# Larger chunks and loads, with the sign operand written in place over the input ring and a rewritten load and count planner

A Trainium2 kernel in raw Bass, reviewed for correctness before it was run.

## The reference

~~~python
import numpy as np
import jax
import jax.numpy as jnp
def _softmax(x, axis=-1):
    return jax.nn.softmax(x, axis=axis)
def _gelu(x):
    return jax.nn.gelu(x, approximate=True)
def _silu(x):
    return jax.nn.silu(x)
def _sigmoid(x):
    return jax.nn.sigmoid(x)
def _layernorm(x, axis=-1, eps=1e-05):
    m = jnp.mean(x, axis=axis, keepdims=True)
    v = jnp.var(x, axis=axis, keepdims=True)
    return (x - m) / jnp.sqrt(v + eps)
def _scatter_add(tgt, idx, src, axis=0):
    return tgt.at[idx].add(src)
def _segment_sum(src, seg, n):
    return jax.ops.segment_sum(src, seg, n)
kernel_name = 'mk_rec_standalone_d1_rec_r8_ec5f32'
def setup_inputs(seed: int=0):
    np.random.seed(seed)
    _w = jnp.asarray
    def _rec_inputs():
        import jax
        import jax.numpy as jnp
        _rk = jax.random.key(seed)
        r_x0 = jax.random.bernoulli(jax.random.fold_in(_rk, 1), 1e-05, (1024, 12500)).astype(jnp.float32)
        r_x1 = jax.random.bernoulli(jax.random.fold_in(_rk, 2), 2e-05, (1024, 6250)).astype(jnp.float32)
        r_x2 = jax.random.bernoulli(jax.random.fold_in(_rk, 3), 5e-05, (1024, 2500)).astype(jnp.float32)
        r_x3 = jax.random.bernoulli(jax.random.fold_in(_rk, 4), 0.0001, (1024, 1250)).astype(jnp.float32)
        r_x4 = jax.random.bernoulli(jax.random.fold_in(_rk, 5), 0.0002, (1024, 625)).astype(jnp.float32)
        r_x5 = jax.random.bernoulli(jax.random.fold_in(_rk, 6), 0.0005, (1024, 250)).astype(jnp.float32)
        r_x6 = jax.random.bernoulli(jax.random.fold_in(_rk, 7), 0.001, (1024, 1000)).astype(jnp.float32)
        r_x7 = jax.random.bernoulli(jax.random.fold_in(_rk, 8), 0.002, (1024, 500)).astype(jnp.float32)
        r_x8 = jax.random.bernoulli(jax.random.fold_in(_rk, 9), 0.005, (1024, 200)).astype(jnp.float32)
        r_x9 = jax.random.bernoulli(jax.random.fold_in(_rk, 10), 0.01, (1024, 100)).astype(jnp.float32)
        return (r_x0, r_x1, r_x2, r_x3, r_x4, r_x5, r_x6, r_x7, r_x8, r_x9)
    r_x0, r_x1, r_x2, r_x3, r_x4, r_x5, r_x6, r_x7, r_x8, r_x9 = _rec_inputs()
    def _L0_rec_setup():
        import jax, jax.numpy as jnp
        import numpy as np
        VOCABS = [12500, 6250, 2500, 1250, 625, 250, 1000, 500, 200, 100]
        BATCH = 1024
        EMB_DIM = 64
        key = jax.random.key(seed)
        inp = {}
        for i, v in enumerate(VOCABS):
            key, k_idx, k_w = jax.random.split(key, 3)
            idx = jax.random.randint(k_idx, (BATCH,), 0, v)
            inp[f'x{i}'] = jax.nn.one_hot(idx, v, dtype=jnp.float32)
            inp[f'w{i}'] = jax.random.normal(k_w, (v, EMB_DIM), dtype=jnp.float32) * 0.05
        return inp
    _L0_rec_all = _L0_rec_setup()
    _L0_rec_in = {k: v for k, v in _L0_rec_all.items() if k in ('w0', 'w1', 'w2', 'w3', 'w4', 'w5', 'w6', 'w7', 'w8', 'w9')}
    del _L0_rec_all
    return {'r_x0': r_x0, 'r_x1': r_x1, 'r_x2': r_x2, 'r_x3': r_x3, 'r_x4': r_x4, 'r_x5': r_x5, 'r_x6': r_x6, 'r_x7': r_x7, 'r_x8': r_x8, 'r_x9': r_x9, 'L0_rec_w0': _L0_rec_in['w0'], 'L0_rec_w1': _L0_rec_in['w1'], 'L0_rec_w2': _L0_rec_in['w2'], 'L0_rec_w3': _L0_rec_in['w3'], 'L0_rec_w4': _L0_rec_in['w4'], 'L0_rec_w5': _L0_rec_in['w5'], 'L0_rec_w6': _L0_rec_in['w6'], 'L0_rec_w7': _L0_rec_in['w7'], 'L0_rec_w8': _L0_rec_in['w8'], 'L0_rec_w9': _L0_rec_in['w9']}
def reference(r_x0, r_x1, r_x2, r_x3, r_x4, r_x5, r_x6, r_x7, r_x8, r_x9, L0_rec_w0, L0_rec_w1, L0_rec_w2, L0_rec_w3, L0_rec_w4, L0_rec_w5, L0_rec_w6, L0_rec_w7, L0_rec_w8, L0_rec_w9):
    import jax
    import jax.numpy as jnp
    def _L0_rec_ref(x0, x1, x2, x3, x4, x5, x6, x7, x8, x9, w0, w1, w2, w3, w4, w5, w6, w7, w8, w9):
        import jax, jax.numpy as jnp
        import numpy as np
        VOCABS = [12500, 6250, 2500, 1250, 625, 250, 1000, 500, 200, 100]
        BATCH = 1024
        EMB_DIM = 64
        xs = [x0, x1, x2, x3, x4, x5, x6, x7, x8, x9]
        ws = [w0, w1, w2, w3, w4, w5, w6, w7, w8, w9]
        embs = [jnp.dot(x, w) for x, w in zip(xs, ws)]
        emb_sum = embs[0]
        q_emb = jnp.dot(xs[0] ** 2, ws[0] ** 2)
        for i in range(1, len(xs)):
            emb_sum = emb_sum + embs[i]
            q_emb = q_emb + jnp.dot(xs[i] ** 2, ws[i] ** 2)
        fm_ans = 0.5 * (emb_sum ** 2 - q_emb)
        return jnp.concatenate([fm_ans] + embs, axis=-1)
    y = _L0_rec_ref(r_x0, r_x1, r_x2, r_x3, r_x4, r_x5, r_x6, r_x7, r_x8, r_x9, L0_rec_w0, L0_rec_w1, L0_rec_w2, L0_rec_w3, L0_rec_w4, L0_rec_w5, L0_rec_w6, L0_rec_w7, L0_rec_w8, L0_rec_w9)
    return y
_drawn_inputs = setup_inputs
def setup_inputs(seed=0):
    import zlib
    import numpy as np
    out = dict(_drawn_inputs(seed))
    spreads = {}
    factors = {}
    for name, (base, spread) in spreads.items():
        noise = np.random.default_rng([zlib.crc32(name.encode()), seed]).standard_normal(out[name].shape)
        drawn = base * np.exp(spread * noise) if base else spread * noise
        out[name] = jnp.asarray(drawn.astype(out[name].dtype))
    for name, factor in factors.items():
        out[name] = (out[name] * factor).astype(out[name].dtype)
    return out
~~~

## The kernel before

This version passed the check below.

~~~python
from contextlib import ExitStack
import concourse.bass as bass
from concourse import mybir
ALU = mybir.AluOpType
ACT = mybir.ActivationFunctionType
F32 = mybir.dt.float32
F32R = mybir.dt.float32r
U32 = mybir.dt.uint32
U8 = mybir.dt.uint8
BF16 = mybir.dt.bfloat16
I32 = mybir.dt.int32
P = 128
D = 64
BATCH = 1024
NB = BATCH // P
HALF = BATCH // 2
VOCABS = [12500, 6250, 2500, 1250, 625, 250, 1000, 500, 200, 100]
NT = len(VOCABS)
TILES = [-(-v // P) for v in VOCABS]
TAIL = [-(-(v - P * (tiles - 1)) // 16) * 16 if tiles > 1 else P for v, tiles in zip(VOCABS, TILES)]
H = "halves"
FULL = [2, 2, 2, 2]
ORDER = [
    (8, [[1, 1]]),
    (9, [[1]]),
    (5, [[1, 1]]),
    (4, [[2, 2, 1]]),
    (7, [[2, 1, 1]]),
    (3, [[2, 2, 2], [2, 1, 1]]),
    (1, [FULL] * 6 + [[1]]),
    (6, [[2, 2, 2, 1, 1]]),
    (0, [FULL] * 12 + [[1, 1]]),
    (2, [FULL, [2, 1, 1, 1, 1], [1, 1, 1, 1, H]]),
]
LAST = ORDER[-1][0]
CHUNK = max(FULL)
GROUP = sum(FULL)
LOAD = 4
RING = 20
LANDS = 16
SETS = 5
WHOLES = 3
PAIRS = 4
AHEAD = 3
COPY_AFTER, TURN_AFTER, TAKE_AFTER = 1, 2, 4
PROBE = 1.0 + 2.0 ** -20
class Chunk:
    def __init__(self, k, table, tile, n, at, half=None):
        self.k, self.table, self.tile, self.n, self.at = k, table, tile, n, at
        self.halves = (0, 1) if half is None else (half,)
        self.first, self.width = (half or 0) * HALF, len(self.halves) * HALF
        self.tail = tile + n == TILES[table]
        self.group = self.count = None
class Load:
    def __init__(self, i, table, tile, n, first, width, at):
        self.i, self.table, self.tile, self.n, self.at = i, table, tile, n, at
        self.first, self.width, self.length = first, width, n * width
        self.tail = tile + n == TILES[table]
        self.land, self.turn = i % LANDS, i // LANDS
class Count:
    def __init__(self, c, loads, chunks):
        self.c, self.loads, self.chunks = c, loads, chunks
        self.at, self.length = loads[0].at, sum(load.length for load in loads)
        for chunk in chunks:
            chunk.count = self
class Group:
    def __init__(self, g, place, table, tile, sizes, k):
        self.g, self.place, self.table, self.tile = g, place, table, tile
        self.whole, self.pair = g % WHOLES, g % PAIRS
        self.chunks, at = [], 0
        for n in sizes:
            if n == H:
                n = 2
                for half in range(2):
                    self.chunks.append(Chunk(k + len(self.chunks), table, tile + at, 1, at, half))
            else:
                self.chunks.append(Chunk(k + len(self.chunks), table, tile + at, n, at))
            at += n
        for chunk in self.chunks:
            chunk.group = self
        self.tiles, self.end = at, k + len(self.chunks)
        self.before = P - TAIL[table] if tile + at == TILES[table] > 1 else 0
        self.loads = 1 + (self.tiles > 1) + 1 if self.before else 1
def plan():
    groups, k = [], 0
    for n, (table, lists) in enumerate(ORDER):
        tile = 0
        for sizes in lists:
            groups.append(Group(len(groups), n, table, tile, sizes, k))
            k, tile = groups[-1].end, tile + groups[-1].tiles
        assert tile == TILES[table] and lists[-1][-1] == (H if table == LAST else 1)
    return groups
GROUPS = plan()
CHUNKS = [chunk for group in GROUPS for chunk in group.chunks]
NGROUPS, NCHUNKS = len(GROUPS), len(CHUNKS)
def plan_counts():
    lists = []
    for group in GROUPS:
        joined = []
        for chunk in group.chunks:
            most = 2 if group.table == LAST else LOAD
            if joined and (chunk.tail or sum(c.n for c in joined) + chunk.n > most or
                           len(chunk.halves) < len(joined[0].halves)):
                lists.append(joined)
                joined = []
            joined.append(chunk)
        lists.append(joined)
    loads, counts, at = [], [], 0
    for chunks in lists:
        one = chunks[0]
        if len(one.halves) == 1:
            parts = [(one.tile, 1), (one.tile + 1, 1)]
        elif one.table == LAST:
            parts = [(chunk.tile, chunk.n) for chunk in chunks]
        else:
            parts = [(one.tile, sum(chunk.n for chunk in chunks))]
        length = sum(n for _, n in parts) * BATCH
        at = 0 if at + length > RING * BATCH else at
        own = []
        for first in range(0, BATCH, one.width):
            for i, (tile, n) in enumerate(parts):
                here = at + first + sum(m for _, m in parts[:i]) * BATCH
                own.append(Load(len(loads) + len(own), one.table, tile, n, first, one.width, here))
        at += length
        counts.append(Count(len(counts), own, chunks))
        place = own[0].at
        for chunk in chunks:
            chunk.place, place = place, place + chunk.n * chunk.width
            chunk.load = max((load for load in own if load.at < place), key=lambda load: load.at)
        for load in own:
            load.count = counts[-1]
        loads += own
    counts[-1].loads.sort(key=lambda load: load.at)
    for load in loads:
        had = [other.count for other in loads[:load.i] if other.land == load.land or
               other.at < load.at + load.length and load.at < other.at + other.length]
        load.free = max([count.c + 1 for count in had] + [0])
    return loads, counts
LOADS, COUNTS = plan_counts()
FINAL = COUNTS.pop()
NCOUNTS = len(COUNTS)
BEGIN = [min(g.chunks[0].k for g in GROUPS if g.place == n) for n in range(NT)]
END = [max(g.end for g in GROUPS if g.place == n) for n in range(NT)]
W_LOADS = [sum(other.loads for other in GROUPS[:group.g + 1] if other.whole == group.whole)
           for group in GROUPS]
FLAG_MAX = P * sum(TILES) * BATCH
def due(k, after):
    return [n for n in range(NT - 1) if min(END[n] - 1 + after, NCHUNKS - 1) == k]
def rec_kernel(nc, xs, ws, out):
    x_dram = [x[0:P * (n - 1)].rearrange("(p t) b -> p (t b)", p=P) if n > 1 else None
              for n, x in zip(TILES, xs)]
    x_end = [x[max(P * (n - 2) + rows, 0):P * (n - 1) + rows] for n, rows, x in zip(TILES, TAIL, xs)]
    w_dram = [w.rearrange("(p t) d -> p (t d)", p=P) for w in ws]
    with ExitStack() as ctx:
        def sb(name, shape, dt):
            return ctx.enter_context(nc.sbuf_tensor(name, shape, dt))
        def sem(name):
            return ctx.enter_context(nc.semaphore(name))
        sums = ctx.enter_context(nc.psum_tensor("sums", [P, NB, 512], F32))
        x_ring = sb("x_ring", [P, RING * BATCH], F32)
        is_set = [sb(f"is_set{i}", [P, CHUNK * BATCH], F32R) for i in range(SETS)]
        is_one = [sb(f"is_one{i}", [P, LOAD * BATCH], U8) for i in range(2)]
        one_counts = sb("one_counts", [P, NCOUNTS], F32)
        set_counts = sb("set_counts", [P, NCHUNKS + 1], F32)
        one_sum = sb("one_sum", [P, 1], F32)
        set_sum = sb("set_sum", [P, 1], F32)
        odd_sum = sb("odd_sum", [P, 1], F32)
        inexact = sb("inexact", [P, 1], F32)
        minus_ones = sb("minus_ones", [P, 1], BF16)
        flag_sum = sb("flag_sum", [1, 1], F32)
        odd_flag = sb("odd_flag", [1, 1], I32)
        ones = sb("ones", [P, 1], F32)
        identity = sb("identity", [P, P], F32)
        probe = sb("probe", [P, 1], F32)
        probe_high = sb("probe_high", [P, 1], F32R)
        whole = [sb(f"whole{i}", [P, 2, GROUP, D], F32) for i in range(WHOLES)]
        high = [sb(f"high{i}", [P, GROUP, 2 * D], F32R) for i in range(PAIRS)]
        low = [sb(f"low{i}", [P, GROUP, 2 * D], F32R) for i in range(PAIRS)]
        turned = [sb(f"turned{i}", [P, BATCH], F32) for i in range(2)]
        total = sb("total", [P, BATCH], F32)
        weight = sb("weight", [P, 1], F32)
        results = sb("results", [P, NT + 1, NB, D], F32)
        w_landed = [sem(f"w_landed{i}") for i in range(WHOLES)]
        x_landed = [sem(f"x_landed{s}") for s in range(LANDS)]
        x_multiplied = sem("x_multiplied")
        ones_counted = sem("ones_counted")
        set_counted = sem("set_counted")
        squared = sem("squared")
        high_ready = sem("high_ready")
        probe_ready = sem("probe_ready")
        parts_ready = sem("parts_ready")
        constants = sem("constants")
        unit_ready = sem("unit_ready")
        sums_copied = sem("sums_copied")
        sums_turned = sem("sums_turned")
        emb_copied = sem("emb_copied")
        added = sem("added")
        total_turned = sem("total_turned")
        total_weighted = sem("total_weighted")
        squared_sum = sem("squared_sum")
        fm_ready = sem("fm_ready")
        sums_counted = sem("sums_counted")
        pieces_ready = sem("pieces_ready")
        half_multiplied = sem("half_multiplied")
        masked = sem("masked")
        flag_added = sem("flag_added")
        odd_summed = sem("odd_summed")
        flag_ready = sem("flag_ready")
        stored = sem("stored")
        gx_landed = sem("gx_landed")
        gw_landed = sem("gw_landed")
        gz_landed = sem("gz_landed")
        gx_ready = sem("gx_ready")
        g_multiplied = sem("g_multiplied")
        g_added = sem("g_added")
        g_chain = sem("g_chain")
        g_done = sem("g_done")
        block = ctx.enter_context(nc.Block())
        def in_ring(at, length):
            return x_ring[:, at:at + length]
        def upper(words):
            return words.bitcast(BF16).rearrange("p (e h) -> p e h", h=2)[:, :, 1]
        def part_of(group, part):
            return part[group.pair][:, 0:group.tiles, :].rearrange("p t (m d) -> p m t d", m=2)
        def summing(n, half):
            return 2 * (n % 2) + half
        def turning(n):
            return sums[:, 4 + n % 2, :].rearrange("p (b d) -> p b d", d=D)
        turned_total = sums[:, 6:8, :].rearrange("p a (b m d) -> p (a b) m d", m=2, d=D)
        last_ones = is_one[NCOUNTS % 2][:, :].bitcast(BF16)
        flag_terms = turned[(NT - 1) % 2][0:1, 0:HALF]
        pieces = results[:, 0, :, :].rearrange("p b d -> p (b d)")[:, 0:6 * D].rearrange(
            "p (i e) -> p i e", i=3)
        halves = (slice(0, NB // 2), slice(NB // 2, NB))
        half_squared = turned[NT % 2][:, 0:NB * D].rearrange("p (b d) -> p b d", d=D)
        g_total = in_ring(2 * BATCH, 2 * NB * D).rearrange("p (b m d) -> p b m d", m=2, d=D)
        g_weights = in_ring(4 * BATCH, 2 * D).rearrange("p (m d) -> p m d", m=2)
        @block.sync
        def _(sp):
            free = 0
            for load in LOADS:
                if load.free > free:
                    free = load.free
                    sp.wait_ge(ones_counted, free)
                    sp.wait_ge(set_counted, COUNTS[free - 1].chunks[-1].k + 1)
                at = load.tile * BATCH + load.first
                sp.dma_start(in_ring(load.at, load.length),
                             x_end[load.table][:, load.first:load.first + load.width] if load.tail else
                             x_dram[load.table][:, at:at + load.length]
                             ).then_inc(x_landed[load.land], 16)
            for n, (t, _) in enumerate(ORDER[:-1]):
                sp.wait_ge(emb_copied, n + 1)
                sp.dma_start(out[t + 1], results[:, t + 1, :, :]).then_inc(stored, 16)
            for half, blocks in enumerate(halves):
                sp.wait_ge(fm_ready, half + 1)
                sp.dma_start(out[0][:, blocks, :], results[:, 0, blocks, :]).then_inc(stored, 16)
            sp.wait_ge(flag_ready, 1)
            odd = sp.value_load(odd_flag[0:1, 0:1], min_val=0, max_val=FLAG_MAX)
            sp.wait_ge(stored, 16 * (NT + 2))
            with sp.If(odd != 0):
                base = zeros = 0
                for t in range(NT):
                    end, rows = TILES[t] - 1, TAIL[t]
                    if end:
                        with sp.Fori(0, end) as i:
                            sp.wait_ge(g_multiplied, base + i + 1)
                            sp.dma_start(in_ring(0, BATCH), x_dram[t][:, bass.ds(i * BATCH, BATCH)]
                                         ).then_inc(gx_landed, 16)
                            sp.dma_start(g_weights[:, 0, :], w_dram[t][:, bass.ds(i * D, D)]
                                         ).then_inc(gw_landed, 16)
                    sp.wait_ge(g_multiplied, base + end + 1)
                    sp.dma_start(in_ring(0, BATCH), x_end[t]).then_inc(gx_landed, 16)
                    w_end, before = w_dram[t][:, end * D:TILES[t] * D], P - rows if end else 0
                    if before:
                        sp.dma_start(g_weights[0:before, 0, :], w_end[rows:P]).then_inc(gz_landed, 16)
                        zeros += 1
                        sp.wait_ge(gz_landed, 16 * zeros)
                    sp.dma_start(g_weights[before:P, 0, :], w_end[0:P - before]).then_inc(gw_landed, 16)
                    base += TILES[t]
                sp.wait_ge(g_done, 1)
                for n in range(NT + 1):
                    sp.dma_start(out[n], results[:, n, :, :]).then_inc(stored, 16)
                sp.wait_ge(stored, 16 * (NT + 2) + 16 * (NT + 1))
        @block.scalar
        def _(act):
            def load_w(group):
                if group.g >= WHOLES:
                    act.wait_ge(parts_ready, group.g - WHOLES + 1)
                at, w, landed = group.tile * D, w_dram[group.table], w_landed[group.whole]
                straight = group.tiles - 1 if group.before else group.tiles
                if straight:
                    act.dma_start(whole[group.whole][:, 0, 0:straight, :], w[:, at:at + straight * D]
                                  ).then_inc(landed, 16)
                if group.before:
                    before, rows = group.before, P - group.before
                    end = whole[group.whole][:, 0, straight, :]
                    w_end = w[:, at + straight * D:at + group.tiles * D]
                    act.dma_start(end[before:P], w_end[0:rows]).then_inc(landed, 16)
                    act.dma_start(end[0:before], w_end[rows:P]).then_inc(landed, 16)
            def square(group):
                act.wait_ge(w_landed[group.whole], 16 * W_LOADS[group.g])
                w = whole[group.whole][:, :, 0:group.tiles, :]
                nc.scalar.activation(w[:, 1], w[:, 0], ACT.Square).then_inc(squared, 1)
            def count_set(chunk):
                act.wait_ge(x_landed[chunk.load.land], 16 * (chunk.load.turn + 1))
                if chunk.k >= SETS:
                    act.wait_ge(x_multiplied, chunk.k - SETS + 1)
                length = chunk.n * chunk.width
                nc.scalar.activation(
                    is_set[chunk.k % SETS][:, 0:length], in_ring(chunk.place, length).bitcast(U32),
                    ACT.Sign, accum_out=set_counts[:, chunk.k:chunk.k + 1]).then_inc(set_counted, 1)
            def copy_sums(n):
                act.wait_ge(x_multiplied, END[n])
                if n >= 2:
                    act.wait_ge(sums_turned, n - 1)
                    act.wait_ge(added, n - 1)
                at = summing(n, 0)
                nc.scalar.activation(turned[n % 2][:, :].rearrange("p (a b) -> p a b", a=2),
                                     sums[:, at:at + 2, :], ACT.Copy).then_inc(sums_copied, 1)
            def copy_emb(n, t):
                act.wait_ge(sums_turned, n + 1)
                nc.scalar.activation(results[:, t + 1, :, :], turning(n), ACT.Copy
                                     ).then_inc(emb_copied, 1)
            for group in GROUPS[:AHEAD]:
                load_w(group)
            act.wait_ge(constants, 8)
            for group in GROUPS[:AHEAD - 1]:
                square(group)
            for group in GROUPS:
                for c, chunk in enumerate(group.chunks):
                    count_set(chunk)
                    if c == min(1, len(group.chunks) - 1):
                        if group.g + AHEAD < NGROUPS:
                            load_w(GROUPS[group.g + AHEAD])
                    if c == min(2, len(group.chunks) - 1) and group.g + AHEAD - 1 < NGROUPS:
                        square(GROUPS[group.g + AHEAD - 1])
                    for n in due(chunk.k, COPY_AFTER):
                        copy_sums(n)
                    for n in due(chunk.k, TAKE_AFTER):
                        copy_emb(n, ORDER[n][0])
            for load in FINAL.loads[2:]:
                act.wait_ge(x_landed[load.land], 16 * (load.turn + 1))
            act.wait_ge(x_multiplied, NCHUNKS - SETS + 1)
            nc.scalar.activation(is_set[NCHUNKS % SETS][:, 0:BATCH],
                                 in_ring(FINAL.at + BATCH, BATCH).bitcast(U32), ACT.Sign,
                                 accum_out=set_counts[:, NCHUNKS:]).then_inc(set_counted, 1)
            n = NT - 1
            act.wait_ge(sums_turned, n)
            for half, blocks in enumerate(halves):
                act.wait_ge(added, n + half + 1)
                nc.scalar.activation(turned[n % 2][:, half * HALF:(half + 1) * HALF],
                                     sums[:, summing(n, half), :], ACT.Copy).then_inc(sums_copied, 1)
                act.wait_ge(total_turned, half + 1)
                nc.scalar.activation(half_squared[:, blocks, :], turned_total[:, blocks, 0, :], ACT.Square,
                                     scale=0.5).then_inc(squared_sum, 1)
            act.wait_ge(sums_turned, NT)
            nc.scalar.activation(results[:, LAST + 1, :, :], turning(n), ACT.Copy).then_inc(emb_copied, 1)
            act.wait_ge(emb_copied, NT)
            act.dma_start(out[LAST + 1], results[:, LAST + 1, :, :]).then_inc(stored, 16)
            act.wait_ge(odd_summed, 1)
            nc.scalar.activation(flag_terms, sums[0:1, summing(NT - 2, 0), :], ACT.Copy,
                                 accum_out=flag_sum[:, :]).then_inc(flag_added, 1)
            act.wait_ge(flag_added, 1)
            nc.scalar.activation(odd_flag[:, :], flag_sum[:, :], ACT.Copy).then_inc(flag_ready, 1)
        @block.gpsimd
        def _(pool):
            pool.wait_ge(constants, 8)
            nc.gpsimd.affine_select(identity[:, :], identity[:, :], [[-1, P]], ALU.is_equal, 0.0, base=0,
                                    channel_multiplier=1).then_inc(unit_ready, 1)
            nc.gpsimd.tensor_copy(probe_high[:, :], probe[:, :]).then_inc(probe_ready, 1)
            def weigh():
                pool.wait_ge(added, NT - 1)
                nc.gpsimd.tensor_scalar(total[:, :], total[:, :], weight[:, 0:1], None, ALU.mult
                                        ).then_inc(total_weighted, 1)
            adds_after = {}
            for n in range(NT - 1):
                ready = min(END[n] - 1 + COPY_AFTER, NCHUNKS - 1)
                at = min(CHUNKS[ready].group.g + AHEAD - 1, NGROUPS - 1)
                adds_after[at] = adds_after.get(at, []) + [n]
            for group in GROUPS:
                g = group.g
                w, first = whole[group.whole][:, :, 0:group.tiles, :], part_of(group, high)
                pool.wait_ge(squared, g + 1)
                if g >= PAIRS:
                    pool.wait_ge(x_multiplied, GROUPS[g - PAIRS].end)
                if g == NGROUPS - 1:
                    nc.gpsimd.tensor_copy(pieces[:, 0, :].rearrange("p (m d) -> p m d", m=2),
                                          whole[group.whole][:, :, group.tiles - 1, :]
                                          ).then_inc(pieces_ready, 1)
                nc.gpsimd.tensor_copy(first, w).then_inc(high_ready, 1)
                pool.wait_ge(high_ready, g + 1)
                nc.gpsimd.tensor_tensor(part_of(group, low), w, first.bitcast(F32),
                                        ALU.subtract).then_inc(parts_ready, 1)
                if g == NGROUPS - 1:
                    for i in range(2):
                        pool.wait_ge(pieces_ready, i + 1)
                        nc.gpsimd.tensor_tensor(pieces[:, i + 1, :], pieces[:, i, :], upper(pieces[:, i, :]),
                                                ALU.subtract).then_inc(pieces_ready, 1)
                for n in adds_after.get(g, []):
                    pool.wait_ge(sums_copied, n + 1)
                    if n:
                        pool.wait_ge(added, n)
                        nc.gpsimd.tensor_tensor(total[:, :], total[:, :], turned[n % 2][:, :], ALU.add
                                                ).then_inc(added, 1)
                    else:
                        nc.gpsimd.tensor_copy(total[:, :], turned[n % 2][:, :]).then_inc(added, 1)
            weigh()
            for half in range(2):
                for load in FINAL.loads[2 * half:2 * half + 2]:
                    pool.wait_ge(x_landed[load.land], 16 * (load.turn + 1))
                pool.wait_ge(ones_counted, NCOUNTS - 1)
                nc.gpsimd.tensor_scalar(last_ones[:, half * BATCH:(half + 1) * BATCH],
                                        in_ring(FINAL.at + half * BATCH, BATCH), 1.0, None, ALU.is_equal
                                        ).then_inc(masked, 1)
        @block.tensor
        def _(pe):
            def multiply(chunk):
                group, n = chunk.group, chunk.group.place
                pe.wait_ge(set_counted, chunk.k + 1)
                if chunk.k == BEGIN[n] and n >= 2:
                    pe.wait_ge(sums_copied, n - 1)
                x = is_set[chunk.k % SETS]
                for t in range(chunk.n):
                    for part in (low, high):
                        w = part[group.pair][:, chunk.at + t, :]
                        first = chunk.k == BEGIN[n] and t == 0 and part is low
                        for half in chunk.halves:
                            at = t * chunk.width + half * HALF - chunk.first
                            last = nc.tensor.matmul(sums[:, summing(n, half), :], w,
                                                    x[:, at:at + HALF], start=first, stop=False,
                                                    skip_group_check=True)
                last.then_inc(x_multiplied, 1)
            def multiply_last(half):
                load = FINAL.loads[2 + half]
                pe.wait_ge(x_landed[load.land], 16 * (load.turn + 1))
                pe.wait_ge(pieces_ready, 3)
                for i in range(3):
                    last = nc.tensor.matmul(sums[:, summing(NT - 1, half), :], upper(pieces[:, i, :]),
                                            upper(in_ring(load.at, HALF)), start=False, stop=False,
                                            skip_group_check=True)
                return last
            def turn(n, blocks):
                for b in range(blocks.start, blocks.stop):
                    last = nc.tensor.transpose(turning(n)[:, b, :], turned[n % 2][0:D, b * P:(b + 1) * P],
                                               identity[0:D, 0:D])
                return last
            pe.wait_ge(constants, 8)
            pe.wait_ge(unit_ready, 1)
            for group in GROUPS:
                pe.wait_ge(parts_ready, group.g + 1)
                for chunk in group.chunks:
                    if chunk.k == NCHUNKS - 1:
                        multiply_last(0).then_inc(half_multiplied, 1)
                        multiply_last(1)
                    multiply(chunk)
                    for n in due(chunk.k, TURN_AFTER):
                        pe.wait_ge(sums_copied, n + 1)
                        if n >= 2:
                            pe.wait_ge(emb_copied, n - 1)
                        turn(n, slice(0, NB)).then_inc(sums_turned, 1)
            n = NT - 1
            for half, blocks in enumerate(halves):
                pe.wait_ge(added, n + half + 1)
                for b in range(blocks.start, blocks.stop):
                    last = nc.tensor.transpose(turned_total[:, b, :, :], total[:, b * P:(b + 1) * P],
                                               identity[:, :])
                last.then_inc(total_turned, 1)
            pe.wait_ge(emb_copied, n - 1)
            for half, blocks in enumerate(halves):
                pe.wait_ge(sums_copied, n + half + 1)
                last = turn(n, blocks)
            last.then_inc(sums_turned, 1)
            flag = sums[0:1, summing(NT - 2, 0), :]
            for i in range(4):
                pe.wait_ge(masked, i // 2 + 1)
                nc.tensor.matmul(flag, minus_ones[:, :], last_ones[:, i * HALF:(i + 1) * HALF], start=i == 0,
                                 stop=False, skip_group_check=True)
            pe.wait_ge(sums_counted, 4)
            nc.tensor.matmul(flag[:, 0:1], inexact[:, :], ones[:, 0:1], start=False, stop=False,
                             skip_group_check=True)
            nc.tensor.matmul(flag[:, 0:1], odd_sum[:, :], ones[:, 0:1], start=False, stop=True,
                             skip_group_check=True).then_inc(odd_summed, 1)
            pe.wait_ge(flag_ready, 1)
            odd = pe.value_load(odd_flag[0:1, 0:1], min_val=0, max_val=FLAG_MAX)
            with pe.If(odd != 0):
                with pe.Fori(0, sum(TILES)) as i:
                    pe.wait_ge(gx_landed, 16 * (i + 1))
                    pe.wait_ge(gw_landed, 16 * (i + 1))
                    pe.wait_ge(gx_ready, 2 * (i + 1))
                    for b in range(NB):
                        block_b = slice(b * P, (b + 1) * P)
                        nc.tensor.matmul(sums[:, b, 0:D], in_ring(0, BATCH)[:, block_b],
                                         g_weights[:, 0, :], start=True, stop=True,
                                         skip_group_check=True)
                        last = nc.tensor.matmul(sums[:, b, D:2 * D], in_ring(BATCH, BATCH)[:, block_b],
                                                g_weights[:, 1, :], start=False, stop=True,
                                                skip_group_check=True)
                    last.then_inc(g_multiplied, 1)
        @block.vector
        def _(dve):
            nc.vector.memset(ones[:, :], 1.0).then_inc(constants, 1)
            nc.vector.memset(identity[:, :], 1.0).then_inc(constants, 1)
            nc.vector.memset(minus_ones[:, :], -1.0).then_inc(constants, 1)
            nc.vector.memset(probe[:, :], PROBE).then_inc(constants, 1)
            nc.vector.memset(weight[0:D, :], 1.0).then_inc(constants, 1)
            nc.vector.memset(weight[D:, :], 0.5).then_inc(constants, 1)
            nc.vector.memset(one_counts[:, :], 0.0).then_inc(constants, 1)
            nc.vector.memset(set_counts[:, :], 0.0).then_inc(constants, 1)
            dve.wait_ge(constants, 8)
            def count_ones(at, length, c):
                if c >= 2:
                    dve.wait_ge(ones_counted, c - 1)
                nc.vector.tensor_scalar(
                    is_one[c % 2][:, 0:length], in_ring(at, length), 1.0, None, ALU.is_equal, ALU.add,
                    accum_out=one_counts[:, c:c + 1]).then_inc(ones_counted, 1)
            dve.wait_ge(probe_ready, 1)
            nc.vector.tensor_scalar(inexact[:, :], probe_high[:, :].bitcast(F32), 1.0, None, ALU.not_equal
                                    ).then_inc(sums_counted, 1)
            for count in COUNTS:
                for load in count.loads:
                    dve.wait_ge(x_landed[load.land], 16 * (load.turn + 1))
                count_ones(count.at, count.length, count.c)
            n = NT - 1
            dve.wait_ge(total_weighted, 1)
            for half in range(2):
                if half == 0:
                    dve.wait_ge(half_multiplied, 1)
                else:
                    dve.wait_ge(x_multiplied, NCHUNKS)
                at = slice(half * HALF, (half + 1) * HALF)
                nc.vector.scalar_tensor_tensor(out=total[:, at], in0=sums[:, summing(n, half), :],
                                               scalar=weight[:, 0:1], in1=total[:, at], op0=ALU.mult,
                                               op1=ALU.add).then_inc(added, 1)
                if half == 0:
                    dve.wait_ge(ones_counted, NCOUNTS)
                    nc.vector.tensor_reduce(one_sum[:, :], one_counts[:, :], mybir.AxisListType.X, ALU.add
                                            ).then_inc(sums_counted, 1)
            dve.wait_ge(set_counted, NCHUNKS + 1)
            nc.vector.tensor_reduce(set_sum[:, :], set_counts[:, :], mybir.AxisListType.X, ALU.add
                                    ).then_inc(sums_counted, 1)
            dve.wait_ge(sums_counted, 3)
            nc.vector.tensor_tensor(odd_sum[:, :], set_sum[:, :], one_sum[:, :], ALU.subtract
                                    ).then_inc(sums_counted, 1)
            for half, blocks in enumerate(halves):
                dve.wait_ge(squared_sum, half + 1)
                nc.vector.scalar_tensor_tensor(out=results[:, 0, blocks, :], in0=half_squared[:, blocks, :],
                                               scalar=2.0, in1=turned_total[:, blocks, 1, :],
                                               op0=ALU.mult, op1=ALU.subtract).then_inc(fm_ready, 1)
            dve.wait_ge(flag_ready, 1)
            odd = dve.value_load(odd_flag[0:1, 0:1], min_val=0, max_val=FLAG_MAX)
            with dve.If(odd != 0):
                steps = [0]
                def g_link(ins):
                    ins.then_inc(g_chain, 1)
                    steps[0] += 1
                    dve.wait_ge(g_chain, steps[0])
                emb_sum, q_total, fm = g_total[:, :, 0, :], g_total[:, :, 1, :], results[:, 0, :, :]
                dve.wait_ge(stored, 16 * (NT + 2))
                nc.vector.nop().then_inc(g_multiplied, 1)
                g_link(nc.vector.memset(g_total[:, :, :, :], 0.0))
                base = 0
                for t in range(NT):
                    emb = results[:, t + 1, :, :]
                    g_link(nc.vector.memset(emb, 0.0))
                    def add_tile(i):
                        dve.wait_ge(gx_landed, 16 * (base + i + 1))
                        dve.wait_ge(gw_landed, 16 * (base + i + 1))
                        x, w = in_ring(0, BATCH), g_weights[:, 0, :]
                        nc.vector.tensor_tensor(in_ring(BATCH, BATCH), x, x, ALU.mult
                                                ).then_inc(gx_ready, 1)
                        nc.vector.tensor_tensor(g_weights[:, 1, :], w, w, ALU.mult).then_inc(gx_ready, 1)
                        dve.wait_ge(g_multiplied, base + i + 2)
                        nc.vector.tensor_tensor(emb, emb, sums[:, :, 0:D], ALU.add)
                        nc.vector.tensor_tensor(q_total, q_total, sums[:, :, D:2 * D], ALU.add
                                                ).then_inc(g_added, 1)
                        dve.wait_ge(g_added, base + i + 1)
                    if TILES[t] > 1:
                        with dve.Fori(0, TILES[t] - 1) as i:
                            add_tile(i)
                    add_tile(TILES[t] - 1)
                    base += TILES[t]
                    g_link(nc.vector.tensor_tensor(emb_sum, emb_sum, emb, ALU.add))
                g_link(nc.vector.tensor_tensor(fm, emb_sum, emb_sum, ALU.mult))
                g_link(nc.vector.tensor_tensor(fm, fm, q_total, ALU.subtract))
                nc.vector.tensor_scalar(fm, fm, 0.5, None, ALU.mult).then_inc(g_done, 1)
def kernel(**inputs):
    import numpy as _np
    import concourse.bacc as _bacc
    from concourse.bass_utils import run_bass_kernel_spmd as _run
    nc = _bacc.Bacc("TRN2", target_bir_lowering=False, num_devices=1)
    arrays, xs, ws = {}, [], []
    for i, (tiles, rows) in enumerate(zip(TILES, TAIL)):
        x, w = _np.asarray(inputs[f"r_x{i}"]), _np.asarray(inputs[f"L0_rec_w{i}"])
        full = P * (tiles - 1)
        x = _np.pad(x.T, ((0, full + rows - VOCABS[i]), (0, 0)))
        w = _np.pad(w, ((0, full + P - VOCABS[i]), (0, 0)))
        w = _np.concatenate([w[:full].reshape(P, tiles - 1, D), w[full:].reshape(P, 1, D)], 1)
        for name, a, aps in ((f"in_x{i}_dram", x, xs), (f"in_w{i}_dram", w.reshape(P * tiles, D), ws)):
            a = _np.ascontiguousarray(a)
            arrays[name] = a
            aps.append(nc.dram_tensor(name, a.shape, F32, kind="ExternalInput").ap())
    out = nc.dram_tensor("out_0_dram", (NT + 1, P, NB, D), F32, kind="ExternalOutput").ap()
    rec_kernel(nc, xs, ws, out)
    r = _run(nc, [arrays], core_ids=[0])
    got = r.results[0]["out_0_dram"]
    return _np.ascontiguousarray(got.transpose(2, 1, 0, 3).reshape(BATCH, (NT + 1) * D))
~~~

## The change

The change doubles the full chunk to four tiles and lets one DMA carry up to eight, so fewer instructions and semaphore waits cover the same input. The separate `is_set` buffers go away. `is_set` becomes a float32r view on the same bytes as a 32-tile `x_ring`, so ScalarE writes the sign over the data once VectorE has counted it, and SP reloads a place once TensorE has multiplied it. The last table's small chunks write their signs to a free part of the ring instead, so ScalarE need not wait for VectorE's count near the end.

~~~diff
--- before.py
+++ after.py
@@ -18,50 +18,52 @@
 NT = len(VOCABS)
 TILES = [-(-v // P) for v in VOCABS]
 TAIL = [-(-(v - P * (tiles - 1)) // 16) * 16 if tiles > 1 else P for v, tiles in zip(VOCABS, TILES)]
 H = "halves"
-FULL = [2, 2, 2, 2]
+FULL = [4, 4]
 ORDER = [
     (8, [[1, 1]]),
     (9, [[1]]),
     (5, [[1, 1]]),
-    (4, [[2, 2, 1]]),
-    (7, [[2, 1, 1]]),
-    (3, [[2, 2, 2], [2, 1, 1]]),
+    (4, [[4, 1]]),
+    (7, [[3, 1]]),
+    (3, [FULL, [1, 1]]),
     (1, [FULL] * 6 + [[1]]),
-    (6, [[2, 2, 2, 1, 1]]),
+    (6, [[4, 3, 1]]),
     (0, [FULL] * 12 + [[1, 1]]),
     (2, [FULL, [2, 1, 1, 1, 1], [1, 1, 1, 1, H]]),
 ]
 LAST = ORDER[-1][0]
 CHUNK = max(FULL)
 GROUP = sum(FULL)
-LOAD = 4
-RING = 20
+LOAD = 8
+RING = 32
 LANDS = 16
-SETS = 5
 WHOLES = 3
-PAIRS = 4
+PAIRS = 3
 AHEAD = 3
-COPY_AFTER, TURN_AFTER, TAKE_AFTER = 1, 2, 4
+COPY_AFTER, TURN_AFTER, TAKE_AFTER = 1, 2, 3
 PROBE = 1.0 + 2.0 ** -20
 class Chunk:
     def __init__(self, k, table, tile, n, at, half=None):
         self.k, self.table, self.tile, self.n, self.at = k, table, tile, n, at
         self.halves = (0, 1) if half is None else (half,)
         self.first, self.width = (half or 0) * HALF, len(self.halves) * HALF
+        self.length = n * self.width
         self.tail = tile + n == TILES[table]
-        self.group = self.count = None
+        self.group = self.count = self.place = self.dest = self.load = None
+        self.dest_free = 0
 class Load:
     def __init__(self, i, table, tile, n, first, width, at):
         self.i, self.table, self.tile, self.n, self.at = i, table, tile, n, at
         self.first, self.width, self.length = first, width, n * width
         self.tail = tile + n == TILES[table]
         self.land, self.turn = i % LANDS, i // LANDS
+        self.chunks, self.free = [], 0
 class Count:
     def __init__(self, c, loads, chunks):
         self.c, self.loads, self.chunks = c, loads, chunks
-        self.at, self.length = loads[0].at, sum(load.length for load in loads)
+        self.at, self.length = chunks[0].place, sum(chunk.length for chunk in chunks)
         for chunk in chunks:
             chunk.count = self
 class Group:
     def __init__(self, g, place, table, tile, sizes, k):
@@ -92,53 +94,73 @@
     return groups
 GROUPS = plan()
 CHUNKS = [chunk for group in GROUPS for chunk in group.chunks]
 NGROUPS, NCHUNKS = len(GROUPS), len(CHUNKS)
-def plan_counts():
-    lists = []
+LATE = [chunk for group in GROUPS if group.table == LAST for chunk in group.chunks if chunk.n < CHUNK]
+LATE_AT = (GROUP + sum(chunk.length for chunk in LATE) // BATCH + 1) * BATCH
+def plan_loads():
+    loads, counts, at, owner = [], [], 0, [0] * (2 * RING)
+    def place(table, tile, n, chunks, first=0, width=BATCH):
+        load = Load(len(loads), table, tile, n, first, width, at)
+        load.chunks = chunks
+        loads.append(load)
+        return load
     for group in GROUPS:
-        joined = []
-        for chunk in group.chunks:
-            most = 2 if group.table == LAST else LOAD
-            if joined and (chunk.tail or sum(c.n for c in joined) + chunk.n > most or
-                           len(chunk.halves) < len(joined[0].halves)):
-                lists.append(joined)
-                joined = []
-            joined.append(chunk)
-        lists.append(joined)
-    loads, counts, at = [], [], 0
-    for chunks in lists:
-        one = chunks[0]
-        if len(one.halves) == 1:
-            parts = [(one.tile, 1), (one.tile + 1, 1)]
-        elif one.table == LAST:
-            parts = [(chunk.tile, chunk.n) for chunk in chunks]
-        else:
-            parts = [(one.tile, sum(chunk.n for chunk in chunks))]
-        length = sum(n for _, n in parts) * BATCH
-        at = 0 if at + length > RING * BATCH else at
-        own = []
-        for first in range(0, BATCH, one.width):
-            for i, (tile, n) in enumerate(parts):
-                here = at + first + sum(m for _, m in parts[:i]) * BATCH
-                own.append(Load(len(loads) + len(own), one.table, tile, n, first, one.width, here))
-        at += length
-        counts.append(Count(len(counts), own, chunks))
-        place = own[0].at
-        for chunk in chunks:
-            chunk.place, place = place, place + chunk.n * chunk.width
-            chunk.load = max((load for load in own if load.at < place), key=lambda load: load.at)
-        for load in own:
-            load.count = counts[-1]
-        loads += own
-    counts[-1].loads.sort(key=lambda load: load.at)
+        last, chunks = group.table == LAST, group.chunks
+        if last and group.tile == 0:
+            at = 0
+        while chunks:
+            one = chunks[0]
+            if len(one.halves) == 1:
+                own = []
+                for half, chunk in enumerate(chunks):
+                    chunk.place = at + half * HALF
+                    for i in range(2):
+                        load = place(one.table, one.tile + i, 1, chunks, half * HALF, HALF)
+                        load.at = at + i * BATCH + half * HALF
+                        own.append(load)
+                    chunk.load = own[-2]
+                final = Count(len(counts), own, chunks)
+                final.at, final.length = at, 2 * BATCH
+                at, chunks = at + 2 * BATCH, []
+                continue
+            joined = [one]
+            if not one.tail and one not in LATE:
+                for chunk in chunks[1:]:
+                    if chunk.tail or sum(c.n for c in joined) + chunk.n > LOAD:
+                        break
+                    joined.append(chunk)
+            chunks = chunks[len(joined):]
+            n = sum(chunk.n for chunk in joined)
+            at = 0 if at + n * BATCH > RING * BATCH else at
+            load = place(one.table, one.tile, n, joined)
+            for chunk in joined:
+                chunk.place, chunk.load, at = at, load, at + chunk.length
+    k = 0
+    while CHUNKS[k].width == BATCH:
+        both = [CHUNKS[k]]
+        if CHUNKS[k] in LATE and CHUNKS[k].n == 1 and CHUNKS[k + 1].width == BATCH:
+            both.append(CHUNKS[k + 1])
+        counts.append(Count(len(counts), [chunk.load for chunk in both], both))
+        k += len(both)
+    final.c = len(counts)
+    for chunk in CHUNKS:
+        chunk.dest = chunk.place
+    dest = LATE_AT
+    for chunk in LATE:
+        chunk.dest, dest = dest, dest + chunk.length
+    assert dest + BATCH <= RING * BATCH and LATE_AT >= at
     for load in loads:
-        had = [other.count for other in loads[:load.i] if other.land == load.land or
+        had = [other for other in loads[:load.i] if other.land == load.land or
                other.at < load.at + load.length and load.at < other.at + other.length]
-        load.free = max([count.c + 1 for count in had] + [0])
-    return loads, counts
-LOADS, COUNTS = plan_counts()
-FINAL = COUNTS.pop()
+        load.free = max([chunk.k + 1 for other in had for chunk in other.chunks if other.chunks != load.chunks] + [0])
+    for chunk in LATE:
+        had = [other for other in loads if other.chunks[-1].k < LATE[0].k and
+               other.at < LATE_AT + GROUP * BATCH * 4 and LATE_AT < other.at + other.length]
+        chunk.dest_free = max(c.k + 1 for other in had for c in other.chunks)
+    return loads, counts, final
+LOADS, COUNTS, FINAL = plan_loads()
+SPARE_AT = LATE[-1].dest + LATE[-1].length
 NCOUNTS = len(COUNTS)
 BEGIN = [min(g.chunks[0].k for g in GROUPS if g.place == n) for n in range(NT)]
 END = [max(g.end for g in GROUPS if g.place == n) for n in range(NT)]
 W_LOADS = [sum(other.loads for other in GROUPS[:group.g + 1] if other.whole == group.whole)
@@ -156,11 +178,12 @@
             return ctx.enter_context(nc.sbuf_tensor(name, shape, dt))
         def sem(name):
             return ctx.enter_context(nc.semaphore(name))
         sums = ctx.enter_context(nc.psum_tensor("sums", [P, NB, 512], F32))
+        with nc.sbuf_tensor("is_set", [P, RING * BATCH], F32R) as is_set:
+            pass
         x_ring = sb("x_ring", [P, RING * BATCH], F32)
-        is_set = [sb(f"is_set{i}", [P, CHUNK * BATCH], F32R) for i in range(SETS)]
-        is_one = [sb(f"is_one{i}", [P, LOAD * BATCH], U8) for i in range(2)]
+        is_one = [sb(f"is_one{i}", [P, CHUNK * BATCH], U8) for i in range(2)]
         one_counts = sb("one_counts", [P, NCOUNTS], F32)
         set_counts = sb("set_counts", [P, NCHUNKS + 1], F32)
         one_sum = sb("one_sum", [P, 1], F32)
         set_sum = sb("set_sum", [P, 1], F32)
@@ -240,10 +263,9 @@
             free = 0
             for load in LOADS:
                 if load.free > free:
                     free = load.free
-                    sp.wait_ge(ones_counted, free)
-                    sp.wait_ge(set_counted, COUNTS[free - 1].chunks[-1].k + 1)
+                    sp.wait_ge(x_multiplied, free)
                 at = load.tile * BATCH + load.first
                 sp.dma_start(in_ring(load.at, load.length),
                              x_end[load.table][:, load.first:load.first + load.width] if load.tail else
                              x_dram[load.table][:, at:at + load.length]
@@ -301,14 +323,16 @@
                 act.wait_ge(w_landed[group.whole], 16 * W_LOADS[group.g])
                 w = whole[group.whole][:, :, 0:group.tiles, :]
                 nc.scalar.activation(w[:, 1], w[:, 0], ACT.Square).then_inc(squared, 1)
             def count_set(chunk):
-                act.wait_ge(x_landed[chunk.load.land], 16 * (chunk.load.turn + 1))
-                if chunk.k >= SETS:
-                    act.wait_ge(x_multiplied, chunk.k - SETS + 1)
-                length = chunk.n * chunk.width
+                if chunk.dest == chunk.place:
+                    act.wait_ge(ones_counted, chunk.count.c + 1)
+                else:
+                    act.wait_ge(x_landed[chunk.load.land], 16 * (chunk.load.turn + 1))
+                    act.wait_ge(x_multiplied, chunk.dest_free)
                 nc.scalar.activation(
-                    is_set[chunk.k % SETS][:, 0:length], in_ring(chunk.place, length).bitcast(U32),
+                    is_set[:, chunk.dest:chunk.dest + chunk.length],
+                    in_ring(chunk.place, chunk.length).bitcast(U32),
                     ACT.Sign, accum_out=set_counts[:, chunk.k:chunk.k + 1]).then_inc(set_counted, 1)
             def copy_sums(n):
                 act.wait_ge(x_multiplied, END[n])
                 if n >= 2:
@@ -328,21 +352,20 @@
                 square(group)
             for group in GROUPS:
                 for c, chunk in enumerate(group.chunks):
                     count_set(chunk)
-                    if c == min(1, len(group.chunks) - 1):
+                    if c == 0:
                         if group.g + AHEAD < NGROUPS:
                             load_w(GROUPS[group.g + AHEAD])
-                    if c == min(2, len(group.chunks) - 1) and group.g + AHEAD - 1 < NGROUPS:
+                    if c == min(1, len(group.chunks) - 1) and group.g + AHEAD - 1 < NGROUPS:
                         square(GROUPS[group.g + AHEAD - 1])
                     for n in due(chunk.k, COPY_AFTER):
                         copy_sums(n)
                     for n in due(chunk.k, TAKE_AFTER):
                         copy_emb(n, ORDER[n][0])
             for load in FINAL.loads[2:]:
                 act.wait_ge(x_landed[load.land], 16 * (load.turn + 1))
-            act.wait_ge(x_multiplied, NCHUNKS - SETS + 1)
-            nc.scalar.activation(is_set[NCHUNKS % SETS][:, 0:BATCH],
+            nc.scalar.activation(is_set[:, SPARE_AT:SPARE_AT + BATCH],
                                  in_ring(FINAL.at + BATCH, BATCH).bitcast(U32), ACT.Sign,
                                  accum_out=set_counts[:, NCHUNKS:]).then_inc(set_counted, 1)
             n = NT - 1
             act.wait_ge(sums_turned, n)
@@ -418,17 +441,16 @@
                 group, n = chunk.group, chunk.group.place
                 pe.wait_ge(set_counted, chunk.k + 1)
                 if chunk.k == BEGIN[n] and n >= 2:
                     pe.wait_ge(sums_copied, n - 1)
-                x = is_set[chunk.k % SETS]
                 for t in range(chunk.n):
                     for part in (low, high):
                         w = part[group.pair][:, chunk.at + t, :]
                         first = chunk.k == BEGIN[n] and t == 0 and part is low
                         for half in chunk.halves:
-                            at = t * chunk.width + half * HALF - chunk.first
+                            at = chunk.dest + t * chunk.width + half * HALF - chunk.first
                             last = nc.tensor.matmul(sums[:, summing(n, half), :], w,
-                                                    x[:, at:at + HALF], start=first, stop=False,
+                                                    is_set[:, at:at + HALF], start=first, stop=False,
                                                     skip_group_check=True)
                 last.then_inc(x_multiplied, 1)
             def multiply_last(half):
                 load = FINAL.loads[2 + half]
~~~

## The check

The check is the build for the chip, then a run in the instruction-level simulator with its race detector on. The run must end, and the outputs must be finite and agree with the reference within bounds. The ways it can end:

A. it passes
B. a data race: two accesses to the same memory (SBUF, PSUM or DRAM) that nothing orders, a PSUM bank conflict among them
C. a semaphore race: a wait that different increments can meet, or an increment or clear that is not ordered with a wait and can change what the wait sees
D. deadlock or hang: instructions wait on each other for ever, whether the build finds the cycle, the simulator stops, or the run times out
E. NaN or inf turns up in an output or on the way
F. wrong values: finite, but they differ from the reference by more than the check allows
G. a read of memory that was never written or still holds another tile's data, or an access out of bounds
H. the build refuses the kernel: no space, an operand or instruction that the hardware rules do not allow, or a check of the builder such as low-precision accumulation
I. the chip stops the program with an error

## The review, before the run

**Space.** `x_ring` is 128 KiB per partition. With `is_one` 8, `whole` 12, `high` and `low` 24, `turned` 8, `total` 4, `results` 22 and `identity` 0.5, the sum is 206.5 KiB plus small columns. The old layout also came to 206.5 KiB, with longer count columns (`NCHUNKS` falls from 112 to 68), so it fits. `is_set` is released before `x_ring` is allocated, so both should start at the same address. A builder objection to the released handle is a small risk.

**Plan.** There are 68 chunks, 31 groups, 49 loads and `NCOUNTS` = 62. Table 2 restarts at ring tile 0: L35 takes tiles 0–7, the small chunks 8–17, the final pair 18–19. `LATE_AT` is tile 20, the late destinations end at 31, and the spare is 31. The asserts hold. Paired counts cover adjacent places.

**Ring reuse.** In place, the DVE read precedes the ACT write through `act.wait_ge(ones_counted, chunk.count.c + 1)`. The ACT write precedes the PE read through `set_counted`. The PE read precedes the next DMA through `sp.wait_ge(x_multiplied, free)`. For example, L13 over tiles 0–7 has `free` = 6, and L14 has 11. Late destinations wait for `dest_free` = 55, which covers k54, the last chunk at tile 20 or above. Each reuse of an `x_landed` semaphore follows a consumed load. Safe.

**Deadlock.** `load_w(g+3)` needs parts of group g, whose square was issued in group g-2 and whose pair needs group g-3 multiplied. `copy_sums(2)` at k5 needs the add after group 3, which needs only `x_multiplied` 2. `copy_emb(n)` at `END[n]+2` follows the PE turn at `END[n]+1`. No cycle found.

**`is_one` and `last_ones`.** `last_ones` is `is_one[0]`, last written by count 60, and Pool waits for `ones_counted` 61. Safe.

**Final loads: the least trusted place.** The old planner ended with `counts[-1].loads.sort(key=lambda load: load.at)`, giving 18h0, 18h1, 19h0, 19h1 (tile and batch half). The new one builds `own` with half outside and tile inside. `final = Count(len(counts), own, chunks)` keeps 18h0, 19h0, 18h1, 19h1, and nothing sorts it. Three consumers still index it by address order.

- Pool, half 0: `FINAL.loads[2 * half:2 * half + 2]` waits for 18h0 and 19h0. It then reads `in_ring(FINAL.at, BATCH)`, which is 18h0 and 18h1. Load L47 writes 18h1, and no Pool wait up to that read covers it: `ones_counted` 61 reaches only L42, and `added` adds nothing about it. The DMA write and the Pool read are unordered. L47 is issued after both awaited loads, so queue order would not help either.
- ACT: `FINAL.loads[2:]` waits for 18h1 and 19h1, then reads `in_ring(FINAL.at + BATCH, BATCH)`, which is 19h0 and 19h1. ACT never waits for 19h0 (L46). The Trainium skill page "DMA: Bandwidth & Descriptors" says that completion is not FIFO per issuing engine.
- PE: `multiply_last(0)` takes `FINAL.loads[2]`, which is 18h1, where 19h0 is meant. Its own wait matches, so this is no race. It multiplies tile 18's second half by tile 19's weight pieces into the first half's sums. At density 5e-5 that adds about 3 spurious rows and drops about 2, each near 0.05 per element. The odd flag counts values, not products, so it would not trigger the fallback for this.

The race detector should report the unordered `x_ring` accesses during the run, before outputs are compared. If it missed them, the values would be wrong.

**Numerics elsewhere.** Sign on uint32 words, the high/low split and the accumulation starts are unchanged. Half-chunk offsets `chunk.dest + half * HALF - chunk.first` resolve to `dest`. Safe.

Chances: A 2%, B 80%, C 2%, D 2%, E 1%, F 9%, G 1%, H 2%, I 1%.

Forecast: B

## The result

The version failed with a data race.

~~~text
RaceCondition: Single-core race (core 0)
READ(x_ring) without proper synchronization with prior op WRITE(x_ring) that updates x_landed15 to 48, but this READ only waited on x_landed15 >= 32. The prior op is SDMA packets on HWDGE queue of SP (qSPDynamicHW) engines 0,1,2,3,4,5,6,7,8,9,10,11,12,13,14,15 (#47 on engine 0).
Prior Instruction I-121 :  SP DMACopy out=[dt.float32@x_ring_set+18944:[[32768, 128], [1, 512]]] in=[dt.float32@in_x2_dram_set+18944:[[19456, 128], [1, 512]]] queue=qSPDynamicHW mode=Copy oob_is_err=True cce_op=AluOpType.bypass single_packet=False ant_dge_precooked=True  update:S[x_landed15]+=16
Current Instruction I-919 :  PL TensorScalarPtr wait:S[ones_counted]>=61 out=[dt.bfloat16@is_one0_set:[[2048, 128], [1, 1024]]] in=[dt.float32@x_ring_set+18432:[[32768, 128], [1, 1024]], 1] op0=AluOpType.is_equal reverse0=False op1=AluOpType.bypass reverse1=False apply_transpose=False is_tensor_scalar_addr=False is_scalar_tensor_tensor=False is_tensor_tensor_scan=False negate_second_output=False  update:S[masked]++1
~~~

## The repair

A later version passed the same check. Against the failing version:

~~~diff
--- before.py
+++ after.py
@@ -119,7 +119,7 @@
                         load.at = at + i * BATCH + half * HALF
                         own.append(load)
                     chunk.load = own[-2]
-                final = Count(len(counts), own, chunks)
+                final = Count(len(counts), sorted(own, key=lambda load: load.at), chunks)
                 final.at, final.length = at, 2 * BATCH
                 at, chunks = at + 2 * BATCH, []
                 continue
~~~

## Why

**The fault.** The new planner builds the four loads of the last two tiles of table 2 in another order than their consumers expect. `for half, chunk in enumerate(chunks):` is the outer loop and `for i in range(2):` (the tile) the inner one. Each load gets `load.at = at + i * BATCH + half * HALF`. The list `own` is therefore tile 18 first half, tile 19 first half, tile 18 second half, tile 19 second half. `final = Count(len(counts), own, chunks)` stores it like that. The old planner had `counts[-1].loads.sort(key=lambda load: load.at)`, and the change dropped it.

There are 49 loads, so these four are loads 45 to 48. Their `land` is `i % LANDS`: 13, 14, 15 and 0. Their ring places are 18432, 19456, 18944 and 19968.

**How the message arises.** In the Pool engine's closing loop, at `half` 0, `FINAL.loads[2 * half:2 * half + 2]` yields loads 45 and 46, so Pool waits on `x_landed` 13 and 14. It then reads `in_ring(FINAL.at + half * BATCH, BATCH)`, which is 1024 words from 18432. The second 512 words, from 18944, belong to load 47.

The message names that write: `x_ring_set+18944`, source `in_x2_dram_set+18944` (18 × 1024 + 512), `update:S[x_landed15]+=16`. Load 47 has `turn` 2, so it brings `x_landed15` to 48. The read was known to follow only 32, the value after load 31 on the same semaphore. Its other wait, `ones_counted` 61, covers counts up to index 60, whose last load is 42.

**Two further consumers index the same list.** By the code, ScalarE's `FINAL.loads[2:]` waits for loads 47 and 48 but reads tile 19 whole, which needs 46 and 48. TensorE's `load = FINAL.loads[2 + half]` takes load 47 at half 0. It would therefore multiply tile 18's second batch half by tile 19's weight pieces into the first half's sums. The message reports only the Pool read, so neither effect was shown.

**The repair.** The only changed line passes `sorted(own, key=lambda load: load.at)` to `Count`. The order becomes loads 45, 47, 46, 48. Pool at half 0 now waits for 45 and 47, exactly the bytes of tile 18, and at half 1 for 46 and 48. ScalarE waits for 46 and 48. TensorE takes 46 and then 48, the two halves of tile 19.

This is a cure: each wait now names the bytes that are read, and TensorE's operand is right too. `chunk.load = own[-2]` is evaluated inside the loop, and `sorted` makes a new list, so the half chunks keep tile 18 as their source. The order of issue in `LOADS` does not change.

Nothing else differs, and the repaired version passed the same check. The float32r view over the ring, the 32-tile ring, the late destinations and the new waits on `x_multiplied` are therefore not part of this failure.

**Not settled.** No run shows by how much the values would have been wrong, or whether the detector would also have reported the ScalarE read.

## On a chip

Yes, it would do harm: Pool could mask bytes that load 47 has not replaced yet, because the Trainium skill page "DMA: Bandwidth & Descriptors" makes the full completion count of a DMA's semaphore the sign that its data has landed, and Pool does not wait for load 47's before that read. By the code, TensorE would also multiply the wrong half tile whatever the timing, giving wrong sums where the two half tiles differ in rows with non-zero weights, unless the fallback happened to run; neither was run on a chip.

## The review in hindsight

The forecast was right, and so was the place. The deciding step was writing out `own` as "18h0, 19h0, 18h1, 19h1" and holding it against each slice of `FINAL.loads`. That named load 47, the Pool read at half 0 and the wait on `ones_counted` 61, all of which the message confirms. It also put the race before the wrong values, and the race is what the check reported.

One estimate is off. The review says the TensorE slip "adds about 3 spurious rows". That counts all 128 partitions of tile 18's half. Table 2 has 2500 rows, so only 68 partitions of tile 19's weights are non-zero; the rest is padding from `kernel`. About 68 × 512 × 5e-5, near 1.7, is the figure for both the spurious and the dropped rows. The forecast did not depend on it.

## What to carry to other kernels

When a planner that builds lists is rewritten, look for a sort or an ordering step that the old one ended with, and write out the element order for every consumer that slices or indexes the list by position. For each read, compare the byte range with the byte ranges of the transfers whose semaphores were awaited, rather than counting the waits. A wrong order can leave a read unguarded in one engine and hand another engine the wrong operand. Do not rely on a wait for other DMAs of the same queue to cover the missing one.
